# A change to a kernel

A Trainium2 kernel in raw Bass. Each change is traced through the code before it is run; then its result is given, and at the end why.

## The inputs

From the reference program:

~~~python
kernel_name = 'mk_adaln_ffn_d1_seqx_r2_9873a9'
~~~

The reference program's inputs, by name, type and shape:

~~~text
x: float32 [8, 512, 2048]
itok_B_3_7: int32 [8]
L0_cond_A: float32 [8, 2048, 16]
L0_cond_B: float32 [8, 16, 2048]
L0_ffn_weight: float32 [2048, 2048]
L0_ffn_bias: float32 [2048]
L0_ffn_gate_w: float32 [8, 2048]
L0_ffn_in_channel_scale: float32 [8, 2048]
L0_ffn_out_channel_scale: float32 [8, 2048]
~~~

## The kernel

This version passes the check below.

~~~python
from contextlib import ExitStack
import concourse.bass as bass
from concourse import mybir
P = 128
F32 = mybir.dt.float32
F16 = mybir.dt.float16
BF16 = mybir.dt.bfloat16
I32 = mybir.dt.int32
FP8 = mybir.dt.float8e4
ALU = mybir.AluOpType
ACT = mybir.ActivationFunctionType
AX = mybir.AxisListType
def adaln_ffn(nc, x, ids, lora_a, lora_b, weight, bias, gate_w, ics, ocs, out):
    NB, S, H = x.shape
    NA, O, R = lora_a.shape
    E = gate_w.shape[0]
    C = H // P
    T = S // P
    QW = 512
    Q = O // QW
    CQ = C // Q
    RE = R * E
    BW = R + E
    CT = 32
    PARTS = 3
    K2 = PARTS * PARTS * E
    UN = Q * T
    WT = O // P
    HALF = C // 2
    OSB = 4
    NPRE = 3
    XTB = 12
    GQ = 2 * CQ
    G = C // GQ
    assert CQ * CT == P and BW <= CT and XTB == GQ + CQ
    assert RE == P and NA * R == P and H == O and Q * CQ == C and CQ == T == 4 and NB == 8
    x_v = x.rearrange("b (t p) h -> b p t h", p=P)
    out_v = out.rearrange("b (t p) h -> b p t h", p=P)
    a_v = lora_a.rearrange("a (p c) r -> p a (c r)", c=C)
    w_v = weight.rearrange("(w p) h -> w p h", p=P)
    with ExitStack() as ctx:
        def sb(name, shape, dt):
            return ctx.enter_context(nc.sbuf_tensor(name, shape, dt))
        def ps(name, shape, dt):
            return ctx.enter_context(nc.psum_tensor(name, shape, dt))
        def sem(name):
            return ctx.enter_context(nc.semaphore(name))
        wt = sb("sign_w_T", [P, C // 2, O], F16)
        wt8 = wt[:].bitcast(FP8).rearrange("p c (o b) -> p c b o", b=2)
        xb = sb("x_rows", [P, 2, T, H], F32)
        bc = sb("bx_weights", [P, C, NA, R], F32)
        bcur = sb("bx_logit_weights_now", [P, 2, C, CT], F32)
        acol = sb("a_cols", [P, NA, C, R], F32)
        icss = sb("in_scale_scaled", [P, E, C], F32)
        icsb = sb("in_scale_entry", [P, E * C], F32)
        g = sb("g_parts", [P, 2, 2, C, RE], F16)
        gtmp = sb("g_full", [P, 2, CQ, RE], F32)
        m = sb("m_rows", [P, O], F32)
        xT = sb("x_T", [P, XTB, T, P], F32)
        biasb = sb("bias_rows", [P, O], F32)
        oparts = sb("out_scale_stack", [K2, O], BF16)
        pT = sb("p_T", [P, 2, T, P], F32)
        rT = sb("r_T", [K2, 2, T, P], BF16)
        scaled = sb("scaled", [P, OSB, QW], F32)
        sgn = scaled[:].rearrange("p n q -> p (n q)")[:, 0:H // 2].bitcast(FP8).rearrange("p (n h) -> p n h", n=2)
        sgnw = scaled[:].rearrange("p n q -> p (n q)")[:, 0:H // 2].bitcast(F16).rearrange("p (n h) -> p n h", n=2)
        brows = m
        erows = xT[:].rearrange("p c t n -> p (c t n)")[0:2 * E, 0:H]
        ecols = erows.rearrange("e (p c) -> e c p", c=C)
        ident = sb("ident", [P, P], F32)
        ident16 = sb("ident16", [P, P], F16)
        identb = sb("identb", [P, P], BF16)
        rw = sb("b_to_logits", [P, NA, E], F32)
        ga = sb("gate_a", [P, E], F32)
        diag = sb("adapter_diag", [P, NA], F32)
        absmax = sb("absmax", [P, NA + 1], F32)
        rowmax = sb("rowmax", [NA + 1, 2], F32)
        pow2 = sb("pow2", [P, NA + 1], F32)
        upscale = sb("upscale", [P, NA + 1], F32)
        unscale = sb("unscale", [P, NA], F32)
        unow = sb("unscale_now", [P, 2], F32)
        idrow = sb("id_row", [1, NB], I32)
        number = sb("number", [1, NB], I32)
        numberf = sb("number_f", [1, NB], F32)
        idf = sb("id_f", [1, NB], F32)
        key = sb("key", [1, NB], F32)
        pairs = sb("pairs", [1, 3, NB, NB], F32)
        rank = sb("rank", [1, NB], F32)
        sortedf = sb("sorted_f", [1, 2, NB], F32)
        order = sb("order", [1, NB], I32)
        adapter = sb("adapter", [1, NB], I32)
        isnew = sb("is_new", [1, NB], I32)
        mx = sb("logit_max", [P, T], F32)
        sm = sb("exp_sum", [P, T], F32)
        rs = sb("exp_sum_inv", [P, T], F32)
        rt = sb("routing", [P, T, E], F32)
        rparts = sb("routing_parts", [P, T, PARTS, PARTS, E], BF16)
        pn = sb("p_rows", [P, T, R, E], F32)
        ofull = pT[:, 0, 0, :]
        op16 = [pT[:, 0, 1 + i, 0:P // 2].bitcast(BF16) for i in range(PARTS)]
        accs = pn[:].rearrange("p t r e -> p (t r e)")
        fold = sb("tile_fold", [P, BW], F32)
        folds = sb("tile_folds", [P, NA, BW], F32)
        foldnow = sb("tile_fold_now", [P, 2, BW], F32)
        spread = sb("rank_spread", [P, CT], F32)
        psM = ps("ps_m", [P, QW], F32)
        psT = ps("ps_x_T", [P, 2, QW], F32)
        psPre = ps("ps_pre", [P, NPRE, QW], F32)
        psOs = ps("ps_oscale", [P, QW], F32)
        psP = ps("ps_p_T", [P, T, P], F32)
        psA = psP[:].rearrange("p t n -> p (t n)")
        psM2 = [psM[:], psPre[:, NPRE - 1]]
        psB = [*psM2, psT[:, 0], psT[:, 1]]
        acc = psA[:, 0:T * BW].rearrange("p (t w) -> p t w", t=T)
        spare = [psA[:, T * BW + i * T * E:T * BW + (i + 1) * T * E].rearrange("p (t e) -> p t e", t=T) for i in range(3)]
        ex, rtp, rd = spare
        psR = psT[:, 0, 0:QW // 2].bitcast(BF16).rearrange("p (t n) -> p t n", t=T)
        psMax = psPre[:, 1, 0:P]
        psE = psOs[:, 0:C * 2 * E].rearrange("p (c e) -> p c e", c=C)
        psW = [psPre[:, 0].bitcast(F16).rearrange("p (c n) -> p c n", c=HALF),
               psOs[:].bitcast(F16).rearrange("p (c n) -> p c n", c=HALF)]
        ids_in = sem("ids_in")
        number_ok = sem("number_ok")
        sort_step = sem("sort_step")
        order_ok = sem("order_ok")
        gate_in = sem("gate_in")
        ics_in = sem("ics_in")
        etr_done = sem("etr_done")
        ics_ok = sem("ics_ok")
        bias_in = sem("bias_in")
        ocs_in = sem("ocs_in")
        a_in = sem("a_in")
        b_in = sem("b_in")
        w_in = [sem(f"w_in{i}") for i in range(4)]
        x_in = [[sem(f"x_in{i}_{q}") for q in range(Q)] for i in range(2)]
        stored = [[[sem(f"stored{i}_{q}_{h}") for h in range(2)] for q in range(Q)] for i in range(2)]
        osplit = sem("osplit")
        ostack_in = sem("ostack_in")
        ident_ok = sem("ident_ok")
        opart_ok = sem("opart_ok")
        max_ok = sem("max_ok")
        amax_done = sem("amax_done")
        rowpow_ok = sem("rowpow_ok")
        powmm_done = sem("powmm_done")
        bcur_zero = sem("bcur_zero")
        fold_ok = sem("fold_ok")
        gcols_ok = sem("gcols_ok")
        gtiles_done = sem("gtiles_done")
        gtiles_ok = sem("gtiles_ok")
        ga_done = sem("ga_done")
        prep = sem("prep")
        rw_ok = sem("rw_ok")
        scale_ok = sem("scale_ok")
        ics_scaled = sem("ics_scaled")
        icsb_ok = sem("icsb_ok")
        gfold_done = sem("gfold_done")
        spread_ok = sem("spread_ok")
        btr_done = sem("btr_done")
        bt_ok = sem("bt_ok")
        folds_ok = sem("folds_ok")
        sign_ok = sem("sign_ok")
        wtr_done = sem("wtr_done")
        wt_ok = sem("wt_ok")
        bcur_ok = sem("bcur_ok")
        gfull_ok = sem("gfull_ok")
        ghigh_ok = sem("ghigh_ok")
        glow_ok = sem("glow_ok")
        xtr_done = sem("xtr_done")
        xT_ok = sem("xT_ok")
        bx_done = sem("bx_done")
        acc_ok = sem("acc_ok")
        fold_done = sem("fold_done")
        m_done = sem("m_done")
        m_ok = sem("m_ok")
        chain = sem("chain")
        exp_in = sem("exp_in")
        exp_ok = sem("exp_ok")
        rp_ok = sem("rp_ok")
        pr_done = sem("pr_done")
        pT_ok = sem("pT_ok")
        rT_ok = sem("rT_ok")
        pre_done = sem("pre_done")
        os_done = sem("os_done")
        oscale_ok = sem("oscale_ok")
        mul_done = sem("mul_done")
        xbias_ok = sem("xbias_ok")
        out_ok = sem("out_ok")
        pool_out_ok = sem("pool_out_ok")
        block = ctx.enter_context(nc.Block())
        FIRST = {1: 5, 2: 7, 3: 9, 4: 11, 5: 13, 6: 15, 11: 16, 12: 17, 13: 18, 15: 19}
        SECOND = {0: 4, 1: 6, 2: 8, 3: 10, 4: 12, 5: 14}
        assert sorted([*FIRST.values(), *SECOND.values()]) == list(range(CQ, C + CQ))
        GROUP = {3: 0, 7: 1}
        FOLD = 7
        TAKE = FOLD + 1
        PTR = UN - 2
        GSLOT = {8: 0, 9: 1, 12: 2, 14: 3}
        SOFT = {FOLD: ([], ["max"]), FOLD + 1: (["shift"], []), FOLD + 2: (["sum"], ["inverse", "routing"]),
                FOLD + 3: (["rows", "part 0"], ["rest 0", "part 1"]), FOLD + 4: (["rest 1", "part 2"], [])}
        SOFTMAX_OPS = [op for s in sorted(SOFT) for ops in SOFT[s] for op in ops]
        X_LOAD = {2: 0, 4: 1, 6: 2, 8: 3}
        SPLIT = {2: 3, 4: Q, 5: Q + 1, 6: Q + 2, 7: Q + 3}
        POOL_TS = (0, 2)
        def bank(k, s):
            return k.at(UN, s) % NPRE
        M_CHUNKS = {1: range(0, 5), 2: range(5, 10), 3: range(10, C)}
        def dve_tiles(s):
            return sum(i % T not in POOL_TS for i in range(s + 1))
        def pool_tiles(s):
            return s + 1 - dve_tiles(s)
        def os_bank(ahead, s):
            return psM[:] if not ahead and s % 2 else psOs[:]
        def unit(table, s, ahead, ahead2):
            u = table.get(s)
            return None if u is None or not (ahead if u < C else ahead2) else u
        class Step:
            def __init__(self, k):
                self.k, self.par = k, k % 2
            def at(self, per, c):
                return per * self.k + c
            def half(self, per, c):
                return self.k // 2 * per + c
        def entries(body):
            for k in range(NB):
                body(Step(k), k < NB - 1, k < NB - 2)
        @block.sync
        def _(sp):
            def entry(dram, k):
                at = order[0:1, k:k + 1] if isinstance(k, int) else order[0:1, bass.ds(k, 1)]
                b = sp.value_load(at, min_val=0, max_val=NB - 1)
                return dram[bass.ds(b, 1)].rearrange("b p t h -> (b p) t h")
            halves = [slice(0, T // 2), slice(T // 2, T)]
            def store_half(dst, par, q, h, tiles):
                sp.dma_start(dst[:, tiles, q * QW:(q + 1) * QW],
                             xb[:, par, tiles, q * QW:(q + 1) * QW]).then_inc(stored[par][q][h], 16)
            def load_half(src, par, q, h):
                sp.dma_start(xb[:, par, halves[h], q * QW:(q + 1) * QW],
                             src[:, halves[h], q * QW:(q + 1) * QW]).then_inc(x_in[par][q], 16)
            def load_x(src, par, q):
                for h in range(2):
                    load_half(src, par, q, h)
            sp.dma_start(idrow[:], ids.rearrange("(a b) -> a b", a=1)).then_inc(ids_in, 16)
            sp.dma_start(acol[:].rearrange("p a c r -> p a (c r)"), a_v).then_inc(a_in, 16)
            for w in range(WT):
                if w == 1:
                    sp.dma_start(brows[:], lora_b.rearrange("a r i -> (a r) i")).then_inc(b_in, 16)
                if w == 2:
                    sp.wait_ge(order_ok, 3)
                    first = entry(x_v, 0)
                if w in X_LOAD:
                    load_x(first, 0, X_LOAD[w])
                if w == 4:
                    sp.dma_start(ofull, ocs.rearrange("e (j n) -> (e j) n", n=P)).then_inc(ocs_in, 16)
                if w >= 4:
                    sp.wait_ge(sign_ok, w - 3)
                sp.dma_start(xb[:, 1, w % 4, :], w_v[w]).then_inc(w_in[w % 4], 16)
            sp.dma_start(biasb[:], bias.rearrange("(a o) -> a o", a=1).broadcast_to([P, O])).then_inc(bias_in, 16)
            sp.wait_ge(opart_ok, 3)
            for i in range(PARTS):
                for jj in range(PARTS):
                    row = (i * PARTS + jj) * E
                    sp.dma_start(oparts[row:row + E, :].rearrange("e (j n) -> e j n", n=P),
                                 op16[jj]).then_inc(ostack_in, 16)
            sp.wait_ge(sign_ok, WT)
            second = entry(x_v, 1)
            for q in range(Q):
                load_x(second, 1, q)
            def last_block(k, here, q):
                for t in range(T):
                    if q == Q - 1 or t % 2 == 1:
                        sp.wait_ge(out_ok, k.at(UN, OSB + dve_tiles(T * q + t)))
                        sp.wait_ge(pool_out_ok, pool_tiles(T * q + t))
                        store_half(here, k.par, q, t // 2, slice(t, t + 1) if q == Q - 1 else halves[t // 2])
            def refill(k, after, q, h):
                sp.wait_ge(stored[k.par][q][h], k.half(16, 16))
                load_half(after, k.par, q, h)
            def body(k, ahead, ahead2):
                here = entry(out_v, k.at(1, 0))
                after = entry(x_v, k.at(1, 2)) if ahead2 else None
                for q in range(Q):
                    if not ahead:
                        last_block(k, here, q)
                        continue
                    for h in range(2):
                        sp.wait_ge(out_ok, k.at(UN, OSB + T * q + halves[h].stop))
                        store_half(here, k.par, q, h, halves[h])
                        if ahead2 and (q, h) != (0, 0):
                            refill(k, after, *((q, 0) if h else (q - 1, 1)))
                if ahead2:
                    refill(k, after, Q - 1, 1)
            entries(body)
            for par in range(2):
                for q in range(Q):
                    for h in range(2):
                        more = 1 if par == 1 and q == Q - 1 else 0
                        sp.wait_ge(stored[par][q][h], 16 * (NB // 2 + more))
        @block.gpsimd
        def _(pool):
            nc.gpsimd.memset(ident[:], 0.0).then_inc(ident_ok, 1)
            pool.wait_ge(ident_ok, 1)
            nc.gpsimd.affine_select(out=ident[:], in_=ident[:], compare_op=ALU.not_equal, fill=1.0, base=0,
                                    pattern=[[-1, P]], channel_multiplier=1).then_inc(ident_ok, 1)
            pool.wait_ge(ident_ok, 2)
            nc.gpsimd.tensor_copy(ident16[:], ident[:]).then_inc(ident_ok, 1)
            nc.gpsimd.tensor_copy(identb[:], ident[:]).then_inc(ident_ok, 1)
            nc.gpsimd.iota(number[:], pattern=[[1, NB]], base=0, channel_multiplier=0).then_inc(number_ok, 1)
            nc.gpsimd.memset(bcur[:], 0.0).then_inc(bcur_zero, 1)
            for jj in range(CQ):
                sl = slice(jj * CT, jj * CT + BW)
                if jj == 0:
                    nc.gpsimd.tensor_copy(fold[:], ident[:, sl]).then_inc(fold_ok, 1)
                else:
                    pool.wait_ge(fold_ok, jj)
                    nc.gpsimd.tensor_tensor(fold[:], fold[:], ident[:, sl], ALU.add).then_inc(fold_ok, 1)
            pool.wait_ge(fold_ok, CQ)
            nc.gpsimd.tensor_copy(folds[:, :, 0:R], fold[:, 0:R].unsqueeze(1).broadcast_to([P, NA, R])).then_inc(fold_ok, 1)
            def adapter_of(k):
                at = adapter[0:1, k:k + 1] if isinstance(k, int) else adapter[0:1, bass.ds(k, 1)]
                return pool.value_load(at, min_val=0, max_val=NA - 1)
            pool.wait_ge(order_ok, 3)
            a01 = [adapter_of(0), adapter_of(1)]
            pool.wait_ge(scale_ok, 1)
            pool.wait_ge(ics_ok, 1)
            nc.gpsimd.tensor_tensor(icss[:], icss[:], upscale[:, NA:NA + 1].unsqueeze(2).broadcast_to([P, E, C]),
                                    ALU.mult).then_inc(ics_scaled, 1)
            pool.wait_ge(ics_scaled, 1)
            def scale_for(a, count, before):
                if before is not None:
                    pool.wait_ge(gfull_ok, before)
                nc.gpsimd.tensor_tensor(icsb[:], icss[:].rearrange("p e c -> p (e c)"),
                                        upscale[:, bass.ds(a, 1)].broadcast_to([P, E * C]), ALU.mult).then_inc(icsb_ok, 1)
                pool.wait_ge(icsb_ok, count)
            def g_full(a, grp):
                cols = acol[:, bass.ds(a, 1)].rearrange("p a c r -> p (a c) r")[:, grp * CQ:(grp + 1) * CQ, :]
                nc.gpsimd.tensor_tensor(gtmp[:, grp % 2].rearrange("p c (r e) -> p c r e", e=E),
                                        cols.unsqueeze(3).broadcast_to([P, CQ, R, E]),
                                        icsb[:].rearrange("p (e c) -> p c e", e=E)[:, grp * CQ:(grp + 1) * CQ]
                                        .unsqueeze(2).broadcast_to([P, CQ, R, E]), ALU.mult).then_inc(gfull_ok, 1)
            def take_weights(a, par):
                nc.gpsimd.tensor_copy(foldnow[:, par], folds[:, bass.ds(a, 1)].rearrange("p a w -> p (a w)")).then_inc(bcur_ok, 1)
                nc.gpsimd.tensor_copy(bcur[:, par, :, 0:R],
                                      bc[:, :, bass.ds(a, 1), :].rearrange("p c a w -> p c (a w)")).then_inc(bcur_ok, 1)
                nc.gpsimd.tensor_copy(unow[:, par:par + 1], unscale[:, bass.ds(a, 1)]).then_inc(bcur_ok, 1)
            for b in range(2):
                for grp in range(Q):
                    if grp == 0:
                        scale_for(a01[b], b + 1, Q * b if b else None)
                    if 4 * b + grp >= 2:
                        pool.wait_ge(glow_ok, 4 * b + grp - 1)
                    g_full(a01[b], grp)
                    if 4 * b + grp == 2:
                        pool.wait_ge(folds_ok, 1)
                        pool.wait_ge(fold_ok, CQ + 1)
                        take_weights(a01[0], 0)
                    if 4 * b + grp == 3:
                        take_weights(a01[1], 1)
            def add_bias(par, q):
                for t in range(T):
                    xs = xb[:, par, t, q * QW:(q + 1) * QW]
                    nc.gpsimd.tensor_tensor(xs, xs, biasb[:, q * QW:(q + 1) * QW], ALU.add).then_inc(xbias_ok, 1)
            pool.wait_ge(bias_in, 16)
            for q in range(Q):
                pool.wait_ge(xtr_done, CQ * (q + 1))
                add_bias(0, q)
            def body(k, ahead, ahead2):
                if ahead2:
                    a = adapter_of(k.at(1, 2))
                def next_g(grp):
                    if not ahead2:
                        return
                    if grp == 0:
                        pool.wait_ge(glow_ok, 2 * Q)
                        scale_for(a, k.at(1, 3), k.at(Q, 2 * Q))
                    g_full(a, grp)
                def next_low(grp):
                    if not ahead2:
                        return
                    sl = slice(grp * CQ, (grp + 1) * CQ)
                    pool.wait_ge(ghigh_ok, k.at(Q, 2 * Q + grp + 1))
                    nc.gpsimd.tensor_tensor(g[:, k.par, 1, sl, :], gtmp[:, grp % 2], g[:, k.par, 0, sl, :],
                                            ALU.subtract).then_inc(glow_ok, 1)
                    if grp + 2 < Q:
                        pool.wait_ge(glow_ok, k.at(Q, 2 * Q + grp + 1))
                def next_bias(q):
                    if not ahead:
                        return
                    pool.wait_ge(xtr_done, k.at(C, C + CQ * (q + 1)))
                    add_bias(1 - k.par, q)
                next_g(0)
                next_g(1)
                next_bias(0)
                if k.k > 0:
                    next_bias(1)
                    next_bias(2)
                next_low(0)
                next_g(2)
                next_low(1)
                next_g(3)
                if ahead2:
                    pool.wait_ge(oscale_ok, k.at(UN, 2))
                    take_weights(a, k.par)
                next_low(2)
                next_low(3)
                if k.k == 0:
                    next_bias(1)
                    next_bias(2)
                next_bias(3)
                if not ahead:
                    pool.wait_ge(xbias_ok, k.at(UN, UN))
                    for q in range(Q):
                        for t in POOL_TS:
                            s = T * q + t
                            pool.wait_ge(mul_done, k.at(UN, s + OSB + 1))
                            xs = xb[:, k.par, t, q * QW:(q + 1) * QW]
                            nc.gpsimd.tensor_tensor(xs, xs, scaled[:, s % OSB], ALU.add).then_inc(pool_out_ok, 1)
            entries(body)
        @block.scalar
        def _(act):
            def g_high(par, grp):
                nc.scalar.activation(g[:, par, 0, grp * CQ:(grp + 1) * CQ, :], gtmp[:, grp % 2], ACT.Copy).then_inc(ghigh_ok, 1)
            def evac_x(e, u):
                n = C * e + u
                act.wait_ge(xtr_done, n + 1)
                if n >= XTB:
                    act.wait_ge(bx_done, (n - XTB) // GQ + 1)
                nc.scalar.activation(xT[:, n % XTB], psT[:, u % 2, :].rearrange("p (t n) -> p t n", t=T), ACT.Copy).then_inc(xT_ok, 1)
            def evac_m(par, q, src=psM[:]):
                return nc.scalar.activation(m[:, q * QW:(q + 1) * QW], src, ACT.Copy, scale=unow[:, par:par + 1])
            def exps(count):
                act.wait_ge(exp_in, count)
                nc.scalar.activation(ex[:], ex[:], ACT.Exp).then_inc(exp_ok, 1)
            def evac_acc(count):
                act.wait_ge(bx_done, count)
                nc.scalar.activation(accs, psA, ACT.Copy).then_inc(acc_ok, 1)
            def evac_pr(par, count):
                act.wait_ge(pr_done, count)
                nc.scalar.activation(pT[:, par], psP[:], ACT.Copy).then_inc(pT_ok, 1)
                nc.scalar.activation(rT[:, par], psR[0:K2], ACT.Copy).then_inc(rT_ok, 1)
            def sign_w(w):
                act.wait_ge(w_in[w % 4], 16 * (w // 4 + 1))
                if w >= 2:
                    act.wait_ge(wtr_done, w - 1)
                nc.scalar.activation(sgn[:, w % 2, :], xb[:, 1, w % 4, :], ACT.Sign, saturate=False).then_inc(sign_ok, 1)
            def evac_x0(*chunks):
                for u in chunks:
                    evac_x(0, u)
            def first_high(n):
                act.wait_ge(gfull_ok, n + 1)
                g_high(n // Q, n % Q)
            def evac_m0(q):
                act.wait_ge(m_done, q + 1)
                evac_m(0, q, psM2[q % 2]).then_inc(m_ok, 1)
            nc.scalar.dma_start(erows[0:E], gate_w).then_inc(gate_in, 16)
            nc.scalar.dma_start(erows[E:2 * E], ics).then_inc(ics_in, 16)
            act.wait_ge(etr_done, 1)
            nc.scalar.activation(icss[:].rearrange("p e c -> p c e"), psE[:, :, E:2 * E], ACT.Copy).then_inc(ics_ok, 1)
            act.wait_ge(bcur_zero, 1)
            nc.scalar.activation(bcur[:, 0, :, 0:E], psE[:, :, 0:E], ACT.Copy).then_inc(gcols_ok, 1)
            def is_new(k):
                return act.value_load(isnew[0:1, k:k + 1], min_val=0, max_val=1)
            act.wait_ge(order_ok, 3)
            news = {k: is_new(k) for k in range(1, NB // 2 + 1)}
            sign_w(0)
            news.update({k: is_new(k) for k in range(NB // 2 + 1, NB)})
            first_high(0)
            sign_w(1)
            first_high(1)
            first_high(2)
            sign_w(2)
            evac_x0(0, 1)
            sign_w(3)
            first_high(3)
            evac_x0(2, 3, 4, 5)
            sign_w(4)
            evac_x0(6, 7)
            sign_w(5)
            first_high(4)
            first_high(5)
            evac_x0(8, 9)
            sign_w(6)
            evac_x0(10, 11)
            act.wait_ge(btr_done, Q)
            act.wait_ge(bcur_ok, 6)
            evac_m0(0)
            sign_w(7)
            first_high(6)
            first_high(7)
            evac_x0(12, 13, 14, 15)
            sign_w(8)
            sign_w(9)
            evac_acc(G)
            sign_w(10)
            exps(1)
            evac_m0(1)
            sign_w(11)
            sign_w(12)
            sign_w(13)
            sign_w(14)
            evac_m0(2)
            sign_w(15)
            act.wait_ge(ostack_in, 16 * K2 // E)
            evac_pr(0, 1)
            evac_m0(Q - 1)
            for u in range(CQ):
                evac_x(1, u)
            nc.scalar.activation(scaled[0:1, 0, 0:1], ident[0:1, 0:1], ACT.Copy).then_inc(oscale_ok, 1)
            def body(k, ahead, ahead2):
                new = news[k.k + 1] if ahead else None
                for s in range(UN):
                    q, t = divmod(s, T)
                    if ahead and s == FOLD:
                        evac_acc(k.at(G, 2 * G))
                    u = unit(FIRST, s, ahead, ahead2)
                    if u is not None:
                        evac_x(k.k + 1, u)
                    if ahead and s == PTR:
                        evac_pr(1 - k.par, k.at(1, 2))
                    act.wait_ge(os_done, k.at(UN, s + 1))
                    if not ahead and s >= OSB and t in POOL_TS:
                        act.wait_ge(pool_out_ok, pool_tiles(s - OSB))
                    else:
                        act.wait_ge(mul_done, k.at(UN, s + 1))
                    nc.scalar.activation(scaled[:, s % OSB, :], os_bank(ahead, s), ACT.Copy).then_inc(oscale_ok, 1)
                    if ahead and q >= 1 and t == 0:
                        with act.If(new == 1):
                            evac_m(1 - k.par, q - 1)
                    if ahead and s == FOLD + 2:
                        exps(k.at(1, 2))
                    u = unit(SECOND, s, ahead, ahead2)
                    if u is not None:
                        evac_x(k.k + 1, u)
                    if ahead2 and s - 1 in GSLOT:
                        grp = GSLOT[s - 1]
                        act.wait_ge(gfull_ok, k.at(Q, 2 * Q + grp + 1))
                        g_high(k.par, grp)
                    if ahead and s == UN - 1:
                        with act.If(new == 1):
                            act.wait_ge(pre_done, k.at(UN, s + 1))
                            evac_m(1 - k.par, Q - 1)
            entries(body)
        @block.vector
        def _(dve):
            V = nc.vector
            def sort_entries():
                steps_done = [0]
                def link(i):
                    steps_done[0] += 1
                    i.then_inc(sort_step, 1)
                    dve.wait_ge(sort_step, steps_done[0])
                def along(a):
                    return a.unsqueeze(1).broadcast_to([1, NB, NB])
                def across(a):
                    return a.unsqueeze(2).broadcast_to([1, NB, NB])
                dve.wait_ge(number_ok, 1)
                dve.wait_ge(ids_in, 16)
                V.tensor_copy(idf[:], idrow[:])
                link(V.tensor_copy(numberf[:], number[:]))
                link(V.scalar_tensor_tensor(out=key[:], in0=idf[:], scalar=float(NB), in1=numberf[:],
                                            op0=ALU.mult, op1=ALU.add))
                link(V.tensor_tensor(pairs[:, 0], along(key[:]), across(key[:]), ALU.is_lt))
                link(V.tensor_reduce(rank[:], pairs[:, 0], AX.X, ALU.add))
                link(V.tensor_tensor(pairs[:, 0], along(rank[:]), across(numberf[:]), ALU.is_equal))
                V.tensor_tensor(pairs[:, 1], pairs[:, 0], along(numberf[:]), ALU.mult)
                link(V.tensor_tensor(pairs[:, 2], pairs[:, 0], along(idf[:]), ALU.mult))
                link(V.tensor_reduce(sortedf[:], pairs[:, 1:3], AX.X, ALU.add))
                V.tensor_copy(order[:], sortedf[:, 0]).then_inc(order_ok, 1)
                V.tensor_copy(adapter[:], sortedf[:, 1]).then_inc(order_ok, 1)
                V.tensor_tensor(isnew[:, 1:NB], sortedf[:, 1, 1:NB], sortedf[:, 1, 0:NB - 1],
                                ALU.not_equal).then_inc(order_ok, 1)
            def split_oscale():
                dve.wait_ge(ocs_in, 16)
                V.tensor_copy(op16[0], ofull).then_inc(opart_ok, 1)
                dve.wait_ge(opart_ok, 1)
                V.tensor_tensor(ofull, ofull, op16[0], ALU.subtract).then_inc(osplit, 1)
                dve.wait_ge(osplit, 1)
                V.tensor_copy(op16[1], ofull).then_inc(opart_ok, 1)
                dve.wait_ge(opart_ok, 2)
                V.tensor_tensor(op16[2], ofull, op16[1], ALU.subtract).then_inc(opart_ok, 1)
            def evac_w(w):
                dve.wait_ge(wtr_done, w + 1)
                V.tensor_copy(wt[:, :, w * P:(w + 1) * P], psW[w % 2]).then_inc(wt_ok, 1)
            def g_low(par, grp, count):
                dve.wait_ge(ghigh_ok, count)
                sl = slice(grp * CQ, (grp + 1) * CQ)
                V.tensor_tensor(g[:, par, 1, sl, :], gtmp[:, grp % 2], g[:, par, 0, sl, :], ALU.subtract).then_inc(glow_ok, 1)
            sort_entries()
            dve.wait_ge(ident_ok, 4)
            V.memset(spread[:, R:CT], 0.0).then_inc(spread_ok, 1)
            V.tensor_reduce(spread[:, 0:R], ident[:].rearrange("p (a r) -> p r a", r=R), AX.X, ALU.add).then_inc(spread_ok, 1)
            V.tensor_reduce(diag[:], ident[:].rearrange("p (a r) -> p a r", r=R), AX.X, ALU.add).then_inc(prep, 1)
            dve.wait_ge(a_in, 16)
            V.tensor_reduce(absmax[:, 0:NA], acol[:].rearrange("p a c r -> p a (c r)"), AX.X, ALU.max,
                            apply_absolute_value=True).then_inc(max_ok, 1)
            dve.wait_ge(ics_ok, 1)
            V.tensor_reduce(absmax[:, NA:NA + 1], icss[:].rearrange("p e c -> p (e c)"), AX.X, ALU.max,
                            apply_absolute_value=True).then_inc(max_ok, 1)
            dve.wait_ge(amax_done, 1)
            V.tensor_reduce(rowmax[:, 0:1], psMax[0:NA + 1, :], AX.X, ALU.max).then_inc(prep, 1)
            dve.wait_ge(prep, 2)
            V.tensor_scalar(rowmax[:, 0:1], rowmax[:, 0:1], 2.0 ** -100, None, ALU.max).then_inc(prep, 1)
            dve.wait_ge(prep, 3)
            V.tensor_scalar(rowmax[:, 1:2].bitcast(I32), rowmax[:, 0:1].bitcast(I32), 0x7F800000, None,
                            ALU.bitwise_and).then_inc(rowpow_ok, 1)
            dve.wait_ge(powmm_done, 1)
            V.tensor_copy(pow2[:], psMax[:, 0:NA + 1]).then_inc(prep, 1)
            dve.wait_ge(prep, 4)
            V.reciprocal(upscale[:], pow2[:]).then_inc(prep, 1)
            V.tensor_scalar(unscale[:], pow2[:, 0:NA], pow2[:, NA:NA + 1], 2.0 ** -13, ALU.mult, ALU.mult).then_inc(prep, 1)
            dve.wait_ge(prep, 5)
            V.tensor_scalar(upscale[:, 0:NA], upscale[:, 0:NA], 2.0 ** 7, None, ALU.mult).then_inc(prep, 1)
            V.tensor_scalar(upscale[:, NA:NA + 1], upscale[:, NA:NA + 1], 2.0 ** 6, None, ALU.mult).then_inc(scale_ok, 1)
            evac_w(0)
            dve.wait_ge(gtiles_done, 1)
            V.tensor_copy(accs[:, 0:P], psA[:, 0:P]).then_inc(gtiles_ok, 1)
            def evac_bt(n):
                dve.wait_ge(btr_done, n + 1)
                V.tensor_copy(bc[:, n * CQ:(n + 1) * CQ, :, :],
                              psB[n].rearrange("p (c a r) -> p c a r", c=CQ, a=NA)).then_inc(bt_ok, 1)
            evac_bt(0)
            evac_bt(1)
            dve.wait_ge(ga_done, 1)
            V.tensor_copy(ga[:], psP[:, 0, 0:E]).then_inc(prep, 1)
            dve.wait_ge(prep, 8)
            V.tensor_tensor(rw[:], ga[:].unsqueeze(1).broadcast_to([P, NA, E]),
                            diag[:].unsqueeze(2).broadcast_to([P, NA, E]), ALU.mult).then_inc(rw_ok, 1)
            g_low(0, 0, 1)
            evac_bt(2)
            evac_bt(3)
            evac_w(1)
            g_low(0, 1, 2)
            dve.wait_ge(gfold_done, 1)
            V.tensor_copy(folds[:, :, R:BW], psA[:, 0:NA * E].rearrange("p (a e) -> p a e", a=NA)).then_inc(folds_ok, 1)
            g_low(0, 2, 3)
            CH = 9
            def softmax(b, op):
                def after(c):
                    dve.wait_ge(chain, b(CH, c))
                logits, bx = acc[:, :, R:BW], acc[:, :, 0:R]
                def parts(i, src):
                    return V.tensor_copy(rparts[:, :, i], src[:].unsqueeze(2).broadcast_to([P, T, PARTS, E]))
                if op == "max":
                    dve.wait_ge(fold_done, b(1, 1))
                    V.tensor_reduce(mx[:], logits, AX.X, ALU.max).then_inc(chain, 1)
                if op == "shift":
                    after(1)
                    V.tensor_tensor(ex[:], logits, mx[:].unsqueeze(2).broadcast_to([P, T, E]),
                                    ALU.subtract).then_inc(exp_in, 1)
                if op == "sum":
                    dve.wait_ge(exp_ok, b(1, 1))
                    V.tensor_reduce(sm[:], ex[:], AX.X, ALU.add).then_inc(chain, 1)
                if op == "inverse":
                    after(2)
                    V.reciprocal(rs[:], sm[:]).then_inc(chain, 1)
                if op == "routing":
                    after(3)
                    V.tensor_tensor(rt[:], ex[:], rs[:].unsqueeze(2).broadcast_to([P, T, E]), ALU.mult).then_inc(chain, 1)
                    V.tensor_tensor(rtp[:], ex[:], rs[:].unsqueeze(2).broadcast_to([P, T, E]), ALU.mult).then_inc(chain, 1)
                if op == "rows":
                    after(4)
                    V.tensor_tensor(pn[:], bx.unsqueeze(3).broadcast_to([P, T, R, E]),
                                    rt[:].unsqueeze(2).broadcast_to([P, T, R, E]), ALU.mult).then_inc(rp_ok, 1)
                if op == "part 0":
                    after(5)
                    parts(0, rtp).then_inc(chain, 1)
                if op == "rest 0":
                    after(6)
                    V.tensor_tensor(rd[:], rtp[:], rparts[:, :, 0, 0, :], ALU.subtract).then_inc(chain, 1)
                if op == "part 1":
                    after(7)
                    parts(1, rd).then_inc(chain, 1)
                if op == "rest 1":
                    after(8)
                    V.tensor_tensor(rd[:], rd[:], rparts[:, :, 1, 0, :], ALU.subtract).then_inc(chain, 1)
                if op == "part 2":
                    after(9)
                    parts(2, rd).then_inc(rp_ok, 1)
            fixed = lambda per, c: c
            for w in range(2, WT):
                evac_w(w)
                if w == 6:
                    split_oscale()
                if w in SPLIT:
                    n = SPLIT[w]
                    g_low(n // Q, n % Q, n + 1)
                if w == 9:
                    for op in SOFTMAX_OPS:
                        softmax(fixed, op)
            def body(k, ahead, ahead2):
                nxt = lambda per, c: k.at(per, per + c)
                def add_tile(s):
                    q, t = divmod(s, T)
                    if not ahead and t in POOL_TS:
                        return
                    dve.wait_ge(mul_done, k.at(UN, s + OSB + 1))
                    dve.wait_ge(xbias_ok, k.at(UN, s + 1))
                    xs = xb[:, k.par, t, q * QW:(q + 1) * QW]
                    V.tensor_tensor(xs, psPre[:, bank(k, s)], xs, ALU.add).then_inc(out_ok, 1)
                for s in range(UN):
                    q, t = divmod(s, T)
                    first, second = SOFT.get(s, ([], [])) if ahead else ([], [])
                    dve.wait_ge(pre_done, k.at(UN, s + 1))
                    dve.wait_ge(oscale_ok, k.at(UN, s + 2))
                    pre, by = psPre[:, bank(k, s)], scaled[:, s % OSB]
                    to = by if not ahead and t in POOL_TS else pre
                    V.tensor_tensor(to, pre, by, ALU.mult).then_inc(mul_done, 1)
                    for op in first:
                        softmax(nxt, op)
                    add_tile(s)
                    for op in second:
                        softmax(nxt, op)
            V.memset(mx[:, 0:1], 0.0).then_inc(out_ok, OSB)
            V.memset(mx[:, 1:2], 0.0).then_inc(mul_done, OSB)
            entries(body)
        @block.tensor
        def _(pe):
            mm = nc.tensor.matmul
            def transpose_x(u, par, loaded, free):
                if loaded is not None:
                    pe.wait_ge(x_in[par][u // CQ], 2 * loaded)
                if free is not None:
                    pe.wait_ge(xT_ok, free)
                for t in range(T):
                    i = nc.tensor.transpose(psT[:, u % 2, t * P:(t + 1) * P], xb[:, par, t, u * P:(u + 1) * P],
                                            ident[:])
                i.then_inc(xtr_done, 1)
            def product_x(e, grp):
                pe.wait_ge(xT_ok, C * e + GQ * (grp + 1))
                for c in range(GQ * grp, GQ * (grp + 1)):
                    jj = c % CQ
                    i = mm(psA[jj * CT:(jj + 1) * CT, :], bcur[:, e % 2, c, :],
                           xT[:, (C * e + c) % XTB].rearrange("p t n -> p (t n)"), start=(c < CQ), stop=(c >= C - CQ))
                i.then_inc(bx_done, 1)
            def fold_tiles(ready, par):
                pe.wait_ge(acc_ok, ready)
                for t in range(T):
                    i = mm(acc[:, t, :], accs[:, t * P:(t + 1) * P], foldnow[:, par], start=True, stop=True)
                i.then_inc(fold_done, 1)
            def product_m(q, chunks, par, to=psM[:], cols=slice(0, QW)):
                sl = slice(q * QW + cols.start, q * QW + cols.stop)
                for c in chunks:
                    for part in range(2):
                        i = mm(to[:, cols], g[:, par, part, c, :], wt8[:, c // 2, c % 2, sl],
                               start=(c == 0 and part == 0), stop=(c == C - 1 and part == 1))
                return i
            def transpose_pr(ready, free):
                pe.wait_ge(rp_ok, ready)
                if free is not None:
                    pe.wait_ge(xT_ok, free)
                for t in range(T):
                    nc.tensor.transpose(psP[:, t, :], pn[:, t].rearrange("p r e -> p (r e)"), ident[:])
                for t in range(T):
                    i = nc.tensor.transpose(psR[0:K2, t, :], rparts[:, t].rearrange("p i j e -> p (i j e)"), identb[:])
                i.then_inc(pr_done, 1)
            def transpose_w(w):
                pe.wait_ge(sign_ok, w + 1)
                if w >= 2:
                    pe.wait_ge(wt_ok, w - 1)
                for c in range(HALF):
                    i = nc.tensor.transpose(psW[w % 2][:, c, :], sgnw[:, w % 2, c:H // 2:HALF], ident16[:])
                i.then_inc(wtr_done, 1)
            news = {}
            def take_new(*entries):
                for k in entries:
                    news[k] = pe.value_load(isnew[0:1, k:k + 1], min_val=0, max_val=1)
            pe.wait_ge(ident_ok, 4)
            pe.wait_ge(gate_in, 16)
            pe.wait_ge(ics_in, 16)
            for c in range(C):
                i = nc.tensor.transpose(psE[:, c, :], ecols[:, c, :], ident[0:2 * E, 0:2 * E])
            i.then_inc(etr_done, 1)
            pe.wait_ge(order_ok, 3)
            take_new(1, 2)
            pe.wait_ge(gcols_ok, 1)
            pe.wait_ge(a_in, 16)
            for c in range(C):
                jj = c % CQ
                i = mm(psA[jj * CT:(jj + 1) * CT, 0:P].rearrange("p (a r) -> p a r", a=NA), bcur[:, 0, c, :],
                       acol[:, :, c, :], start=(c < CQ), stop=(c >= C - CQ))
            i.then_inc(gtiles_done, 1)
            take_new(3)
            pe.wait_ge(max_ok, 2)
            mm(psMax[0:NA + 1, :], absmax[:], ident[:], start=True, stop=True).then_inc(amax_done, 1)
            take_new(4)
            pe.wait_ge(rowpow_ok, 1)
            mm(psMax[:, 0:NA + 1], rowmax[:, 1:2].broadcast_to([NA + 1, P]), ident[0:NA + 1, 0:NA + 1],
               start=True, stop=True).then_inc(powmm_done, 1)
            take_new(5)
            transpose_w(0)
            pe.wait_ge(b_in, 16)
            for c in range(C):
                i = nc.tensor.transpose(psB[c // CQ][:, (c % CQ) * P:(c % CQ + 1) * P], brows[:, c * P:(c + 1) * P],
                                        ident[:])
                if c % CQ == CQ - 1:
                    i.then_inc(btr_done, 1)
            pe.wait_ge(gtiles_ok, 1)
            pe.wait_ge(fold_ok, CQ)
            mm(psA[:, 0:E], accs[:, 0:P], fold[:, 0:E], start=True, stop=True).then_inc(ga_done, 1)
            take_new(6)
            transpose_w(1)
            pe.wait_ge(rw_ok, 1)
            pe.wait_ge(spread_ok, 2)
            for jj in range(CQ):
                i = mm(psA[jj * CT:(jj + 1) * CT, 0:NA * E], spread[:], rw[:].rearrange("p a e -> p (a e)"),
                       start=True, stop=True)
            i.then_inc(gfold_done, 1)
            take_new(7)
            def transpose_x0(*chunks):
                for u in chunks:
                    transpose_x(u, 0, 16 if u % CQ == 0 else None, u - 1 if u >= 2 else None)
            def transpose_x1(*chunks):
                for u in chunks:
                    transpose_x(u, 1, 16 if u == 0 else None, C + u - 1)
            def first_m(n, *parts):
                q, h = divmod(n, 2)
                for t in parts:
                    if t == 0:
                        pe.wait_ge(wt_ok, 2 * (n + 1))
                        if n == 0:
                            pe.wait_ge(bt_ok, 2)
                        if h == 0 and q >= 2:
                            pe.wait_ge(m_ok, q - 1)
                    if n == 0:
                        pe.wait_ge(glow_ok, t + 1)
                    i = product_m(q, range(t * CQ, (t + 1) * CQ), 0, psM2[q % 2], slice(h * QW // 2, (h + 1) * QW // 2))
                    if h == 1 and t == T - 1:
                        i.then_inc(m_done, 1)
            pe.wait_ge(bt_ok, Q)
            transpose_x0(0, 1)
            first_m(0, 0, 1)
            transpose_w(2)
            transpose_x0(2, 3)
            first_m(0, 2)
            transpose_w(3)
            transpose_x0(4, 5)
            first_m(0, 3)
            transpose_x0(6, 7)
            first_m(1, 0)
            transpose_w(4)
            first_m(1, 1)
            pe.wait_ge(bcur_ok, 3)
            product_x(0, 0)
            transpose_w(5)
            transpose_x0(8, 9)
            first_m(1, 2)
            transpose_x0(10, 11)
            first_m(1, 3)
            first_m(2, 0)
            transpose_w(6)
            first_m(2, 1, 2, 3)
            transpose_w(7)
            transpose_x0(12, 13, 14, 15)
            first_m(3, 0)
            product_x(0, 1)
            transpose_w(8)
            first_m(3, 1, 2)
            transpose_w(9)
            fold_tiles(1, 0)
            first_m(3, 3)
            transpose_w(10)
            first_m(4, 0, 1, 2)
            transpose_w(11)
            transpose_pr(2, C)
            first_m(4, 3)
            transpose_w(12)
            first_m(5, 0, 1, 2)
            transpose_w(13)
            first_m(5, 3)
            first_m(6, 0)
            transpose_w(14)
            first_m(6, 1, 2)
            transpose_w(15)
            first_m(6, 3)
            first_m(7, 0, 1, 2, 3)
            pe.wait_ge(rT_ok, 1)
            transpose_x1(0, 1, 2, 3)
            pe.wait_ge(ostack_in, 16 * K2 // E)
            def body(k, ahead, ahead2):
                def wait_pre(s):
                    u = s - NPRE
                    if ahead or u < 0:
                        pe.wait_ge(out_ok, k.at(UN, OSB + u + 1))
                    elif u % T in POOL_TS:
                        pe.wait_ge(mul_done, k.at(UN, OSB + u + 1))
                    else:
                        pe.wait_ge(out_ok, k.at(UN, OSB + dve_tiles(u)))
                def slots(new):
                    for s in range(UN):
                        q, t = divmod(s, T)
                        sl = slice(q * QW, (q + 1) * QW)
                        def transpose(table):
                            u = unit(table, s, ahead, ahead2)
                            if u is None:
                                return
                            if u < C:
                                loaded = k.half(16, 16 + 16 * k.par) if u % CQ == 0 else None
                                transpose_x(u, 1 - k.par, loaded, k.at(C, C + u - 1))
                            else:
                                loaded = k.half(16, 32) if u == C else None
                                transpose_x(u - C, k.par, loaded, k.at(C, C + u - 1))
                        if ahead and s in GROUP:
                            if GROUP[s] == 0:
                                pe.wait_ge(bcur_ok, k.at(3, 6))
                            product_x(k.k + 1, GROUP[s])
                        transpose(FIRST)
                        if ahead and s == PTR:
                            transpose_pr(k.at(2, 4), k.at(C, 2 * C + CQ - 1) if ahead2 else None)
                        if ahead and s == UN - 1:
                            with pe.If(new == 1):
                                product_m(q, M_CHUNKS[t], 1 - k.par)
                        if k.k == 0 and t == 0:
                            pe.wait_ge(m_ok, q + 1)
                        if s == 0:
                            pe.wait_ge(pT_ok, k.at(1, 1))
                            pe.wait_ge(rT_ok, k.at(1, 1))
                        pe.wait_ge(oscale_ok, k.at(UN, s + 1 if ahead or s < 2 else s))
                        mm(os_bank(ahead, s), rT[:, k.par, t, :], oparts[:, sl], start=True, stop=True).then_inc(os_done, 1)
                        wait_pre(s)
                        mm(psPre[:, bank(k, s)], pT[:, k.par, t, :], m[:, sl], start=True, stop=True).then_inc(pre_done, 1)
                        transpose(SECOND)
                        if ahead and t >= 1 and s < UN - 1:
                            if s == 1:
                                pe.wait_ge(glow_ok, k.at(Q, 2 * Q))
                            if t == 1:
                                pe.wait_ge(oscale_ok, k.at(UN, s + 2))
                            with pe.If(new == 1):
                                product_m(q, M_CHUNKS[t], 1 - k.par)
                        if ahead and s == FOLD:
                            fold_tiles(k.at(1, 2), 1 - k.par)
                slots(news[k.k + 1] if ahead else None)
            entries(body)
_INS = ['x', 'itok_B_3_7', 'L0_cond_A', 'L0_cond_B', 'L0_ffn_weight', 'L0_ffn_bias', 'L0_ffn_gate_w',
        'L0_ffn_in_channel_scale', 'L0_ffn_out_channel_scale']
def kernel(**inputs):
    import numpy as _np
    import concourse.bacc as _bacc
    from concourse import mybir as _mybir
    from concourse.bass_utils import run_bass_kernel_spmd as _run
    nc = _bacc.Bacc("TRN2", target_bir_lowering=False, num_devices=1, dynamic_dma_scratch_size=1024)
    arrays, args = {}, []
    for name in _INS:
        a = _np.ascontiguousarray(inputs[name])
        arrays[f"in_{name}_dram"] = a
        args.append(nc.dram_tensor(f"in_{name}_dram", a.shape, _mybir.dt.from_np(a.dtype), kind="ExternalInput").ap())
    shape = inputs['x'].shape
    args.append(nc.dram_tensor("out_0_dram", shape, _mybir.dt.float32, kind="ExternalOutput").ap())
    adaln_ffn(nc, *args)
    r = _run(nc, [arrays], core_ids=[0])
    return r.results[0]["out_0_dram"]
~~~

## The check

Each version is built for the chip and then run in the instruction-level simulator with its race detector on. The run must end, and the outputs must be finite and agree with the reference within bounds. A version can fail by a data race, a semaphore race, a deadlock, NaN or inf, wrong values, a read of memory that it has not written, or a refusal by the build. The simulator fills memory that was never written with NaN and refuses most reads of bytes that still belong to an earlier tile. The race detector takes semaphore waits and drains, with what follows from them, as order. Queue order serves between TensorE's matmuls and transposes, except in the row-tile case below; on another engine it does not order a compute instruction's write after an earlier compute instruction's read, whatever the distance. It also counts as data races, when nothing orders them, two engines on one PSUM bank and 32-partition quadrant, reads included; two matmuls from different row tiles of one tiling mode into one bank and quadrant; and two Pool instructions in which different Q7 cores both read or both write the same 16 partitions, the cores being counted from each operand's start partition. A wait on an engine's compute instruction covers its earlier compute instructions. Most reads of SBUF or PSUM bytes last written under another tensor's name are refused, padding included.

## Change 1, to the kernel above

~~~diff
--- before.py
+++ after.py
@@ -176,6 +176,8 @@
         exp_in = sem("exp_in")
         exp_ok = sem("exp_ok")
         rp_ok = sem("rp_ok")
+        part_ok = sem("part_ok")
+        rest_ok = sem("rest_ok")
         pr_done = sem("pr_done")
         pT_ok = sem("pT_ok")
         rT_ok = sem("rT_ok")
@@ -196,7 +198,8 @@
         PTR = UN - 2
         GSLOT = {8: 0, 9: 1, 12: 2, 14: 3}
         SOFT = {FOLD: ([], ["max"]), FOLD + 1: (["shift"], []), FOLD + 2: (["sum"], ["inverse", "routing"]),
-                FOLD + 3: (["rows", "part 0"], ["rest 0", "part 1"]), FOLD + 4: (["rest 1", "part 2"], [])}
+                FOLD + 3: (["rows"], []), FOLD + 4: ([], ["rest 0"]), FOLD + 5: ([], ["rest 1"])}
+        PART = {FOLD + 4: 0, FOLD + 5: 1, FOLD + 6: 2}
         SOFTMAX_OPS = [op for s in sorted(SOFT) for ops in SOFT[s] for op in ops]
         X_LOAD = {2: 0, 4: 1, 6: 2, 8: 3}
         SPLIT = {2: 3, 4: Q, 5: Q + 1, 6: Q + 2, 7: Q + 3}
@@ -429,6 +432,13 @@
             def exps(count):
                 act.wait_ge(exp_in, count)
                 nc.scalar.activation(ex[:], ex[:], ACT.Exp).then_inc(exp_ok, 1)
+            def part(i, per_entry):
+                if i == 0:
+                    act.wait_ge(chain, per_entry(5, 5))
+                else:
+                    act.wait_ge(rest_ok, per_entry(2, i))
+                nc.scalar.activation(rparts[:, :, i], (rtp if i == 0 else rd)[:].unsqueeze(2).broadcast_to([P, T, PARTS, E]),
+                                     ACT.Copy).then_inc(part_ok if i < 2 else rp_ok, 1)
             def evac_acc(count):
                 act.wait_ge(bx_done, count)
                 nc.scalar.activation(accs, psA, ACT.Copy).then_inc(acc_ok, 1)
@@ -492,7 +502,10 @@
             sign_w(10)
             exps(1)
             evac_m0(1)
+            part(0, lambda per, c: c)
             sign_w(11)
+            part(1, lambda per, c: c)
+            part(2, lambda per, c: c)
             sign_w(12)
             sign_w(13)
             sign_w(14)
@@ -526,6 +539,8 @@
                             evac_m(1 - k.par, q - 1)
                     if ahead and s == FOLD + 2:
                         exps(k.at(1, 2))
+                    if ahead and s in PART:
+                        part(PART[s], lambda per, c: k.at(per, per + c))
                     u = unit(SECOND, s, ahead, ahead2)
                     if u is not None:
                         evac_x(k.k + 1, u)
@@ -631,13 +646,11 @@
             dve.wait_ge(gfold_done, 1)
             V.tensor_copy(folds[:, :, R:BW], psA[:, 0:NA * E].rearrange("p (a e) -> p a e", a=NA)).then_inc(folds_ok, 1)
             g_low(0, 2, 3)
-            CH = 9
+            CH = 5
             def softmax(b, op):
                 def after(c):
                     dve.wait_ge(chain, b(CH, c))
                 logits, bx = acc[:, :, R:BW], acc[:, :, 0:R]
-                def parts(i, src):
-                    return V.tensor_copy(rparts[:, :, i], src[:].unsqueeze(2).broadcast_to([P, T, PARTS, E]))
                 if op == "max":
                     dve.wait_ge(fold_done, b(1, 1))
                     V.tensor_reduce(mx[:], logits, AX.X, ALU.max).then_inc(chain, 1)
@@ -659,21 +672,13 @@
                     after(4)
                     V.tensor_tensor(pn[:], bx.unsqueeze(3).broadcast_to([P, T, R, E]),
                                     rt[:].unsqueeze(2).broadcast_to([P, T, R, E]), ALU.mult).then_inc(rp_ok, 1)
-                if op == "part 0":
+                if op == "rest 0":
+                    dve.wait_ge(part_ok, b(2, 1))
                     after(5)
-                    parts(0, rtp).then_inc(chain, 1)
-                if op == "rest 0":
-                    after(6)
-                    V.tensor_tensor(rd[:], rtp[:], rparts[:, :, 0, 0, :], ALU.subtract).then_inc(chain, 1)
-                if op == "part 1":
-                    after(7)
-                    parts(1, rd).then_inc(chain, 1)
+                    V.tensor_tensor(rd[:], rtp[:], rparts[:, :, 0, 0, :], ALU.subtract).then_inc(rest_ok, 1)
                 if op == "rest 1":
-                    after(8)
-                    V.tensor_tensor(rd[:], rd[:], rparts[:, :, 1, 0, :], ALU.subtract).then_inc(chain, 1)
-                if op == "part 2":
-                    after(9)
-                    parts(2, rd).then_inc(rp_ok, 1)
+                    dve.wait_ge(part_ok, b(2, 2))
+                    V.tensor_tensor(rd[:], rd[:], rparts[:, :, 1, 0, :], ALU.subtract).then_inc(rest_ok, 1)
             fixed = lambda per, c: c
             for w in range(2, WT):
                 evac_w(w)
~~~

### Trace

1. The hunks in order:
- Semaphores `part_ok` and `rest_ok` are added.
- `SOFT` changes: "rows" stays at slot 10, "rest 0" goes to slot 11 second, "rest 1" to slot 12 second. `PART` = {11: 0, 12: 1, 13: 2}.
- ScalarE gains `part(i, per_entry)`. It reads `rtp` or `rd` (PSUM), writes `rparts` (SBUF bf16), waits on `chain` or `rest_ok`, and increments `part_ok` or `rp_ok`.
- The prologue on ScalarE gets part 0 after `evac_m0(1)`, and parts 1 and 2 after `sign_w(11)`.
- The entry loop on ScalarE gets `part` after `exps`.
- `CH` goes from 9 to 5, and VectorE's `parts` is removed.
- "rest 0" waits `part_ok` and `chain` 5, and increments `rest_ok`. "rest 1" waits `part_ok` 2.

2. Counts of `chain`. The increments are max 1, sum 2, inverse 3, routing 4 and 5. "shift" increments `exp_in`, and "rows" increments `rp_ok`. That gives five per entry, so `CH = 5` agrees. For entry 1, `k.at(5, 10)` at k=0 gives 10, which is met by the second routing write. For the last entry, k=6: 5*6+10 = 40 = 8*5. `part_ok` gets 2 per entry (i=0, 1), and `rest_ok` gets 2. ScalarE waits for `rest_ok` 1 and 2 in the prologue, 3 and 4 at k=0. The counts agree.

3. `rp_ok` now has two producers: "rows" on VectorE and part 2 on ScalarE. TensorE waits for 2, then 4. Could another pair reach 2? Rows of entry 1 comes after its fold, which TensorE issues well after its wait for 2. Within one entry both increments are required to make 2. The wait is met by one set only.

4. Operand legality. ScalarE reads fp32 PSUM, and writes bf16 to SBUF, which needs no 4-byte rule. The input is [P, T, 3, E] with a stride-0 broadcast, and the output `rparts[:, :, i]` has the same shape. Copy is already used on this engine with PSUM input. `rd` is written by "rest 0" before part 1 reads it (`rest_ok`), and `rtp` by routing before part 0. The names are views of `psP`, the same tensor.

5. Reuse of `rparts`. Part 0 of a later entry overwrites bytes that `transpose_pr` read earlier. ScalarE ran `evac_pr`, which waits `pr_done`, before that. This closes for every entry, the prologue's `evac_pr(0, 1)` included.

6. Does the prologue deadlock? VectorE stands in w=9 with `wt_ok` at 10. Part 0 follows `evac_m0(1)`, which needs `m_done` 2 from `first_m(3, 3)`, needing `wt_ok` 8: reached. VectorE then waits for `part_ok` 2, which ScalarE gives after `sign_w(11)`. That needs `wtr_done` 10, from `transpose_w(9)`, which needs `wt_ok` 8: reached. TensorE's `transpose_w(10)` needs 9 and `first_m(4, ...)` needs 10, both there. `transpose_pr(2, C)` then waits for part 2, whose predecessors do not need TensorE past it. No cycle.

7. Does the entry loop deadlock? ScalarE's part 0 at slot 11 needs routing of slot 9. VectorE's "rest 0" at slot 11 needs part 0, issued after the slot 11 `scaled` that VectorE already took. Part 1 at slot 12 needs `rest_ok` of slot 11, and "rest 1" at slot 12 needs part 1. Part 2 at slot 13 needs "rest 1" of slot 12. `transpose_pr` sits at slot 14. Nothing loops.

8. Which bank do the new reads touch? `psP` is [128, 4, 128] fp32, 2 KiB per partition: one bank. `acc`, `ex`, `rtp` and `rd` are all slices of `psA`, the same bank, on all four quadrants. The Trainium skill's PSUM page says that two engines on one bank and quadrant at once collide, ScalarE read with VectorE read included, even at disjoint columns. Every VectorE access there must therefore be ordered against every new ScalarE read.

9. Question: is "rows" ordered against part 0? "rows" is `V.tensor_tensor(pn[:], bx.unsqueeze(3)..., rt[:]..., ALU.mult)`, with `bx = acc[:, :, 0:R]` in that bank. It waits `after(4)` and increments `rp_ok`. Part 0 waits `chain` 5 only, the increment of the second routing write, which comes before "rows" on VectorE. A wait on routing covers what precedes it, not "rows" after it. In the other direction, "rows" waits for nothing that part 0 raises.

10. Could another wait close the pair in the prologue? ScalarE's preceding wait is `m_done` 2. TensorE reaches it with `wt_ok` 8, raised by `evac_w(7)`, before the w=9 softmax. Its `transpose_pr`, the sole reader of `rp_ok`, comes later. So no edge runs from "rows" to part 0, and both become ready upon the same routing completion.

11. Could the entry loop close it? At slot 11 of k=0, ScalarE waits `mul_done` 12. With the initial 4, that is the multiply of slot 7, while "rows" follows the multiply of slot 10. `os_done` 12 comes through TensorE, whose `wait_pre(10)` asks `out_ok` 12, the add of slot 7. Neither covers "rows", so the slot shift leaves the same pair open there.

12. The remaining pairs in the bank. "rest 0" waits for `part_ok` 1, part 1 waits for `rest_ok` 1, "rest 1" waits for `part_ok` 2, and part 2 waits for `rest_ok` 2. These alternate cleanly. "rest 0" follows "rows", so parts 1 and 2 are ordered after "rows". TensorE's write into `psP` waits for `rp_ok` 2, after part 2. In the old code all these readers sat on VectorE, so the question of "rows" against part 0 did not arise.

13. Weighing. Sums, shapes, counts and progress hold. The one fault is part 0 on ScalarE and "rows" on VectorE reading the same PSUM bank and quadrants with no order, first in the prologue and again in each entry with a successor. The absence of an edge is independent of timing, and the check counts reads as well. A data race is expected.

Verdict before the run: it fails with a data race (chance of passing: 5 in 100).

### Result

The version failed with a data race.

~~~text
PsumBankConflict: PSUM bank conflict (core 0): Activation READ(ps_p_T) and the earlier DVE READ(ps_p_T) both use PSUM bank 7, partitions 0-31, and nothing orders them: the earlier instruction is DVE instruction #62 and engine Activation is only synchronized with DVE instructions through #61.
Prior Instruction I-3120 : DVE TensorTensor wait:S[chain]>=4 out=[dt.float32@p_rows_set:[[512, 128], [1, 512]]] in=[dt.float32@ps_p_T_set:[[512, 128], [24, 4], [1, 16], [0, 8]], dt.float32@routing_set:[[32, 128], [8, 4], [0, 16], [1, 8]]] op=AluOpType.mult  update:S[rp_ok]++1
Current Instruction I-1968 : ACT Activation wait:S[chain]>=5 out=[dt.bfloat16@routing_parts_set:[[288, 128], [72, 4], [1, 24]]] in=[dt.float32@ps_p_T_set+128:[[512, 128], [8, 4], [0, 3], [1, 8]], 0, 1, 0] func=ActivationFunctionType.Copy  update:S[part_ok]++1
~~~

## Trying a fix

Step 9 found this: DVE #62, `chain`>=4, is "rows"; the Activation read, `chain`>=5, is part 0, ordered only through #61, the second routing write. Part 0 must wait for "rows", whose `rp_ok` increment already exists, in the prologue and every entry.

~~~diff
--- before.py
+++ after.py
@@ -435,5 +435,5 @@
             def part(i, per_entry):
                 if i == 0:
-                    act.wait_ge(chain, per_entry(5, 5))
+                    act.wait_ge(rp_ok, per_entry(2, 1))
                 else:
                     act.wait_ge(rest_ok, per_entry(2, i))
~~~

`rp_ok` reaches 1, then 3, 5 and so on only with "rows", since part 2 follows part 0 on ScalarE. That wait also covers the earlier routing writes, so dropping `chain` loses nothing. "rows" sits in slot 10 and needs nothing from part 0 in slot 11, so no cycle arises. The remaining risk is a second fault that the conflict hid, such as another pair on bank 7; the alternating waits make that unlikely. Chance of passing: 90 in 100.

The patched version passed the check.

The pass confirms the order in the prologue and in each entry with a successor. It is a cure: `rp_ok` counts "rows", and the replaced `chain` wait is covered with it. The overlap of the two conflicting reads is given up. Issuing the `rtp` multiply after "rows" under the old wait is another place to mend, untested. The patched version was not run on a chip.

## Why change 1 failed

The deciding rule is in the check's text and the Trainium skill's PSUM page: two engines on one bank and quadrant conflict, reads included, where nothing orders them. In the passing kernel the copy that read `rtp` ran on VectorE, like "rows", so this pair did not involve two engines. On a chip, overlapping reads of this kind raise `PSUM_COLLISION` and mostly return wrong data (measured on trn2 by that page). This kernel on a chip: not run.

The trace in hindsight. The forecast was right, and by the true cause. Step 9 decided it, and steps 10 and 11 ruled out the indirect orders; their counts hold on recount (`m_done` 2 with `wt_ok` 8, `mul_done` 12 = 4 + 8, `out_ok` 12). One phrase in step 10 is false: "both become ready upon the same routing completion". "rows" waits for the first routing write, and part 0 waits for the second. The missing edge is unaffected. The failing run confirms the prologue pair; the same pair in the entry loop follows from the code but was not reported.

To carry over. When an access to PSUM moves from one engine to another, check that it is ordered against every access, read or write, that the other engines make to that bank and quadrant. A wait on one instruction's increment does not cover an access that the same engine issues after it.
